# A change to a kernel

A Trainium2 kernel in raw Bass. Each change is traced through the code before it is run; then its result is given, and at the end why.

## The inputs

The reference program's inputs, by name, type and shape:

~~~text
x: float32 [256, 512]
src: int32 [8192]
dst: int32 [8192]
L0_gnn_W: float32 [512, 512]
L0_gnn_b: float32 [512]
L0_gnn_diffusion_weights: float32 [4]
L0_mix_w_qkv: float32 [1536, 512]
L0_mix_w_out: float32 [512, 512]
L0_mix_gamma: float32 [512]
L0_ffn_w_gating: float32 [512, 16]
L0_ffn_w1: float32 [16, 512, 64]
L0_ffn_w2: float32 [16, 64, 512]
L1_gnn_W1: float32 [512, 512]
L1_gnn_a_src1: float32 [8, 64]
L1_gnn_a_dst1: float32 [8, 64]
L1_gnn_b1: float32 [512]
L1_gnn_g1: float32 [512]
L1_gnn_beta1: float32 [512]
L1_gnn_W2: float32 [512, 512]
L1_gnn_a_src2: float32 [1, 512]
L1_gnn_a_dst2: float32 [1, 512]
L1_gnn_b2: float32 [512]
L1_gnn_g2: float32 [512]
L1_gnn_beta2: float32 [512]
L1_mix_W_qkv: float32 [512, 1536]
L1_mix_W_out: float32 [512, 512]
L1_mix_b_out: float32 [512]
L1_ffn_Wr: float32 [512, 8]
L1_ffn_br: float32 [8]
L1_ffn_W1: float32 [8, 512, 64]
L1_ffn_b1: float32 [8, 64]
L1_ffn_W2: float32 [8, 64, 512]
L1_ffn_b2: float32 [8, 512]
~~~

## The kernel

This version passes the check below. Parts that the changes do not touch are left out, as marked.

~~~python
import concourse.bass as bass
from concourse import mybir
from contextlib import ExitStack
def gps_two_layers(nc, A, out):
    f32, bf16, f32r = mybir.dt.float32, mybir.dt.bfloat16, mybir.dt.float32r
    i32, u32 = mybir.dt.int32, mybir.dt.uint32
    ALU, ACT, AX = mybir.AluOpType, mybir.ActivationFunctionType, mybir.AxisListType
    P = 128
    N, D = A["x"].shape
    T = N // P
    C = D // P
    EDGES = A["src"].shape[0]
    ET = EDGES // P
    H, HD = 8, 64
    STEPS = A["diffusion"].shape[0] - 1
# ... lines 16 to 26 left out
    with ctx:
        def sb(name, shape, dt=f32):
            return ctx.enter_context(nc.sbuf_tensor(name, shape, dt))
        def sem(name):
            return ctx.enter_context(nc.semaphore(name))
        UNIT, RAWS = 2 * D, 18
# ... lines 33 to 35 left out
        ORDER = ["k0", "q0", "v0", "gnn0", "out0", "w1t", "up0", "w2t", "down0",
                 "gat1", "k1", "q1", "v1", "out1", "gat2", "up1", "down1"]
        unit_of, units = {}, []
        for name in ORDER:
            unit_of[name] = len(units)
            parts = A[name].shape[1] * A[name].shape[2] // UNIT
            flat = A[name].rearrange("p c n -> p (c n)")
            units += [(name, flat[:, i * UNIT:(i + 1) * UNIT]) for i in range(parts)]
        U = len(units)
        class Weight:
            def __init__(self, name):
                self.first, self.width = unit_of[name], A[name].shape[2]
                self.units = A[name].shape[1] * self.width // UNIT
            def unit(self, c):
                return self.first + c * self.width // UNIT
            def at(self, c, c0=0, c1=None):
                o = c * self.width + c0
                n = (self.width if c1 is None else c1) - c0
                return raw[:, (self.first + o // UNIT) % RAWS, o % UNIT:o % UNIT + n]
            def low(self, c):
                o = c * self.width
                return raw_r[:, (self.first + o // UNIT) % RAWS, o % UNIT:o % UNIT + self.width]
# ... lines 58 to 66 left out
        row = {n: rows[:, i, :] for i, n in enumerate(row_names)}
# ... lines 68 to 76 left out
        before = sb("before", [P, P])
# ... lines 78 to 80 left out
        iota_bf = sb("iota_bf", [P, N], bf16)
        iota_f = sb("iota_f", [P, EXPERTS[0]])
        minus_half = sb("minus_half", [P, T])
        edges = sb("edges", [P, 2, ET])
        turn = sb("turn", [P, ET])
        radix = sb("radix", [P, ET])
        xa = sb("xa", [P, T, D])
        xb = sb("xb", [P, T, D])
        xn = sb("xn", [P, T, D])
        xT = sb("xT", [P, C, N])
        q = sb("q", [P, T, D])
        v = sb("v", [P, T, D])
        with nc.sbuf_tensor("xT_lo", [P, C, N], f32r) as xT_lo:
            pass
# ... lines 95 to 100 stand in the diff
        yT = sb("yT", [P, C, N])
        ctxbd = sb("ctxbd", [P, C, P])
        hr = sb("hr", [P, T, D])
        sums_i = hr[:, 0, :].bitcast(i32).rearrange("p (g n) -> p g n", g=2)
        sums = hr[:, 1, :].rearrange("p (g n) -> p g n", g=2)
        steps = sb("steps", [P, N + 1])
        both_hi = sb("both_hi", [P, 2, T * D], f32r)
        both_lo = sb("both_lo", [P, 2, T * D], f32r)
        high = [b[:, i, t * D:(t + 1) * D] for b in (both_hi, both_lo) for i in range(2) for t in range(T)]
        def square(b, i):
            return b[:, i, 0:T * N].rearrange("p (t n) -> p t n", t=T)
        walk_hi, walk_lo = square(both_hi, 0), square(both_lo, 0)
        inner_hi, inner_lo = square(both_hi, 1), square(both_lo, 1)
        reach = xn[:, 0, :].rearrange("p (t n) -> p t n", t=T)
# ... lines 115 to 128 left out
        x1g = xn
        A2 = 2 * H + 2
        wa = sb("wa", [P, C, A2])
        al = sb("al", [P, T, 2 * H])
# ... lines 133 to 165 left out
        bank = [ctx.enter_context(nc.psum_tensor(f"bank{i}", [P, 512], f32)) for i in range(8)]
        x_in, edges_in, small_in, b_down_in = [sem("x_in0"), sem("x_in1")], sem("edges_in"), sem("small_in"), sem("b_down_in")
        raw_in = [sem(f"raw_in{i}") for i in range(RAWS)]
        b_down_ready = sem("b_down_ready")
        selectors_ready = sem("selectors_ready")
        consts, iota_ready, iota_bf_ready = sem("consts"), sem("iota_ready"), sem("iota_bf_ready")
        var_ready, rstd_ready, xn_ready = sem("var_ready"), sem("rstd_ready"), sem("xn_ready")
        xT_full, xT_ready = sem("xT_full"), [sem("xT_ready0"), sem("xT_ready1")]
        k_full, kmax_ready, ekT_ready, ek_full, ek_ready = (sem(n) for n in
            ["k_full", "kmax_ready", "ekT_ready", "ek_full", "ek_ready"])
        q_full, q_shifted, q_exp, q_ready, qT_full, qT_ready = (sem(n) for n in
            ["q_full", "q_shifted", "q_exp", "q_ready", "qT_full", "qT_ready"])
        v_full, v_ready, ctx_full, ctx_ready = (sem(n) for n in
            ["v_full", "v_ready", "ctx_full", "ctx_ready"])
        yT_full, yT_ready, o_full, mix_ready = (sem(n) for n in
            ["yT_full", "yT_ready", "o_full", "mix_ready"])
        onehot_used, turn_ready, steps_ready = sem("onehot_used"), sem("turn_ready"), sem("steps_ready")
        onehot_ready, sums_full, countT_ready, count_full, linked_ready, count_ready = (sem(n) for n in
            ["onehot_ready", "sums_full", "countT_ready", "count_full", "linked_ready", "count_ready"])
        h_full, hr_ready, walk_rounded, walk_ready, twice_full = (sem(n) for n in
            ["h_full", "hr_ready", "walk_rounded", "walk_ready", "twice_full"])
        inner_made, inner_rounded, inner_ready, inner_full, reach_ready = (sem(n) for n in
            ["inner_made", "inner_rounded", "inner_ready", "inner_full", "reach_ready"])
        reached_full, sum_made, centred_ready, mix_scaled, xb_scaled = (sem(n) for n in
            ["reached_full", "sum_made", "centred_ready", "mix_scaled", "xb_scaled"])
        logits_full, shift_ready, gexp_ready, masks_ready, pos_full = (sem(n) for n in
            ["logits_full", "shift_ready", "gexp_ready", "masks_ready", "pos_full"])
        gate_ready, gateT_full, gateT_rounded, gateT_ready, spread_full = (sem(n) for n in
            ["gate_ready", "gateT_full", "gateT_rounded", "gateT_ready", "spread_full"])
        up_full, up_ready, gated, down_full = (sem(n) for n in
            ["up_full", "up_ready", "gated", "down_full"])
        wa_full, wa_ready, al_full, al_ready, alT_full, alT_rounded, alT_ready = (sem(n) for n in
            ["wa_full", "wa_ready", "al_full", "al_ready", "alT_full", "alT_rounded", "alT_ready"])
        src_full, max_ready, mT_full, mT_rounded, mT_ready, hx_full, hx_ready = (sem(n) for n in
            ["src_full", "max_ready", "mT_full", "mT_rounded", "mT_ready", "hx_full", "hx_ready"])
        dst_full, z_ready, max_full, shifted, exp_ready, weight_ready = (sem(n) for n in
            ["dst_full", "z_ready", "max_full", "shifted", "exp_ready", "weight_ready"])
        agg_full, y_ready, elu_exp, out_ready, stored = (sem(n) for n in
            ["agg_full", "y_ready", "elu_exp", "out_ready", "stored"])
        degree_ready = sem("degree_ready")
        kinv_ready, sign_loaded = sem("kinv_ready"), sem("sign_loaded")
        xn_less_one, sum_full = sem("xn_less_one"), sem("sum_full")
        waT_full, waT_ready = sem("waT_full"), sem("waT_ready")
        gate_copied = sem("gate_copied")
# ... lines 210 to 222 stand in the diff
        def half(b, i, n=N):
            return bank[b][:, i * n:(i + 1) * n]
        @block.sync
        def _(sp):
            for t in range(T):
                sp.dma_start(xa[:, t, :], A["x"][t * P:(t + 1) * P, :]).then_inc(x_in[t], 16)
            def load(u0, u1):
                for u in range(u0, u1):
                    if u >= RAWS:
                        sp.wait_ge(*last_read[units[u - RAWS][0]])
                    sp.dma_start(raw[:, u % RAWS, :], units[u][1]).then_inc(raw_in[u % RAWS], 16)
            load(0, 8)
            sp.dma_start(b_down1, A["b_down1"]).then_inc(b_down_in, 16)
            sp.dma_start(w_gate[:, :, :], A["gate"]).then_inc(small_in, 16)
            sp.dma_start(diffusion[:, :], A["diffusion"].partition_broadcast(P)).then_inc(small_in, 16)
            for n in row_names:
                sp.dma_start(row[n], A[n].partition_broadcast(P)).then_inc(small_in, 16)
            sp.dma_start(b_router[:, :], A["b_router"].partition_broadcast(P)).then_inc(small_in, 16)
            sp.dma_start(b_up1[:, :], A["b_up1"]).then_inc(small_in, 16)
            sp.dma_start(w_router[:, :, :], A["router"]).then_inc(small_in, 16)
            for a, n in enumerate(("a_src1", "a_dst1")):
                sp.dma_start(att1[:, a, :], A[n]).then_inc(small_in, 16)
# ... lines 245 to 251 stand in the diff
            sp.wait_ge(stored, 16 * T)
        SMALLS = 16 * (2 + len(row_names) + 7)
        @block.gpsimd
        def _(pool):
            n = [0]
            def then(ins):
                n[0] += 1
                ins.then_inc(pool_step, 1)
                pool.wait_ge(pool_step, n[0])
            def fill(dst, base, pattern, cm):
                then(nc.gpsimd.affine_select(out=dst, in_=dst.bitcast(f32), compare_op=ALU.not_equal, fill=1.0,
                                             base=base, pattern=pattern, channel_multiplier=cm))
            nc.gpsimd.iota(iota_i[:, :], pattern=[[1, N]], base=0, channel_multiplier=0).then_inc(iota_ready, 1)
            then(nc.gpsimd.memset(minus_half[:, :], -0.5))
            then(nc.gpsimd.memset(ident[:, :], 0.0))
            fill(ident[:, :], 0, [[-1, P]], 1)
            then(nc.gpsimd.memset(stacked[:, :, :].bitcast(f32), 0.0))
            then(nc.gpsimd.memset(b_down[:, :].bitcast(f32), 0.0))
# ... lines 270 to 276 left out
            then(nc.gpsimd.memset(headmask[:, :, :], 0.0))
# ... lines 278 to 280 left out
            then(nc.gpsimd.memset(ones[:, :], 1.0))
            then(nc.gpsimd.affine_select(out=before[:, :], in_=ones[:, :], compare_op=ALU.is_gt, fill=0.0,
                                         base=0, pattern=[[1, P]], channel_multiplier=-1))
            for a in range(2):
                then(nc.gpsimd.tensor_tensor(attblk[:, :, a * H:(a + 1) * H], headmask[:, :, :],
# ... lines 286 to 289 left out
                nc.gpsimd.tensor_tensor(rstd[:, t:t + 1], veps[:, t:t + 1], minus_half[:, t:t + 1], ALU.pow)\
                    .then_inc(rstd_ready, 1)
                pool.wait_ge(mix_scaled, t + 1)
                nc.gpsimd.tensor_tensor(mixed[:, t, :], mixed[:, t, :], x_rows[:, t, :], ALU.add).then_inc(mix_ready, 1)
            roots(2)
            pool.wait_ge(masks_ready, 1)
            then(nc.gpsimd.memset(spread[:, :, :, :].bitcast(f32), 0.0))
            for p in (0, LOW):
                fill(spread[p:p + EXPERTS[0], :, :, :], 0, [[-2, 8], [-1, 2], [0, FF]], 1)
            then(nc.gpsimd.memset(pick[:, :, :].bitcast(f32), 0.0))
            fill(pick[0:2 * H, :, :], 0, [[-1, 2 * H], [0, P]], 1)
            low = pick[LOW:LOW + 2 * H, :, :]
            nc.gpsimd.affine_select(out=low, in_=low.bitcast(f32), compare_op=ALU.not_equal,
# ... lines 303 to 310 stand in the diff
                                        row["b1"].rearrange("p (h n) -> p h n", h=H), ALU.add).then_inc(hx_biased, 1)
# ... lines 312 to 319 stand in the diff
        @block.scalar
        def _(act):
            def copy(dst, src):
                return nc.scalar.activation(dst, src, ACT.Copy)
            def xT_part(i, b):
                act.wait_ge(xT_full, T * i + 1)
                if i:
                    act.wait_ge(*xT_read[i])
                copy(xT[:, :, 0:P], bank[b][:, :].rearrange("p (c n) -> p c n", c=C)).then_inc(xT_ready[0], 1)
            def mix_exps(L, parts=range(C)):
                for m in parts:
                    act.wait_ge(kmax_ready, 2 * L + m // 2 + 1)
                    if L:
                        act.wait_ge(yT_full, 2)
                    nc.scalar.activation(ekT[:, m, :], half(4 + m // 2, m % 2), ACT.Exp,
                                         bias=kmax[:, m:m + 1], accum_out=ksum[:, m:m + 1]).then_inc(ekT_ready, 1)
# ... lines 336 to 339 left out
            def mix_v(L, banks, tiles=range(T)):
                for t in tiles:
                    act.wait_ge(v_full, 2 * L + t + 1)
                    if L:
                        act.wait_ge(ctx_full, 1)
                    copy(v[:, t, :], bank[banks[t]][:, :]).then_inc(v_ready, 1)
            def yT_part(L, banks, parts=range(2)):
                for j in parts:
                    act.wait_ge(yT_full, 2 * L + j + 1)
                    if L:
                        act.wait_ge(o_full, 2)
                    copy(yT[:, 2 * j:2 * j + 2, :], bank[banks[j]][:, :].rearrange("p (c n) -> p c n", c=2))\
# ... lines 352 to 356 left out
            def elu(g, tiles=range(T)):
                for t in tiles:
                    act.wait_ge(y_ready, T * g + t + 1)
                    nc.scalar.activation(g_b[:, t, :], g_a[:, t, :], ACT.Exp).then_inc(elu_exp, 1)
            def walk_high():
                act.wait_ge(degree_ready, 1)
                act.wait_ge(linked_ready, 2)
                for t in range(T):
                    nc.scalar.activation(walk_hi[:, t, :], linked[:, t, :].bitcast(f32), ACT.Copy,
                                         scale=degree[:, t:t + 1]).then_inc(walk_rounded, 1)
            def inner_high():
                for t in range(T):
                    act.wait_ge(inner_made, t + 1)
                    copy(inner_hi[:, t, :], inner[:, t, :]).then_inc(inner_rounded, 1)
            def gateT_part(L, b):
                act.wait_ge(gateT_full, L + 1)
                copy(gateT[0:EXPERTS[L], :], bank[b][0:EXPERTS[L], 0:N]).then_inc(gateT_rounded, 1)
                if L:
                    act.wait_ge(gateT_rounded, L + 1)
                    copy(gateT[2 * LOW:2 * LOW + EXPERTS[1], :], gateT[0:EXPERTS[1], :].bitcast(f32))\
# ... lines 377 to 383 left out
            for a, n in enumerate(("src", "dst")):
                nc.scalar.dma_start(edges_i[:, a, :], A[n].rearrange("(p j) -> p j", p=P)).then_inc(edges_in, 16)
# ... lines 386 to 395 left out
            for t in range(T):
                act.wait_ge(ek_full, t + 1)
                copy(ek[:, t, :], bank[4 + t][:, :]).then_inc(ek_ready, 1)
            for j in range(2):
                act.wait_ge(qT_full, j + 1)
                copy(qT[:, 2 * j:2 * j + 2, :], bank[4 + j][:, :].rearrange("p (c n) -> p c n", c=2))\
# ... lines 402 to 404 left out
            copy(count[:, :, :], bank[3][:, :].rearrange("p (c n) -> p c n", c=T)).then_inc(count_ready, 1)
            inner_high()
            for t in range(T):
                act.wait_ge(centred_ready, t + 1)
                act.wait_ge(rstd_ready, T + t + 1)
                nc.scalar.activation(mixed[:, t, :], mixed[:, t, :], ACT.Copy, scale=rstd[:, t:t + 1])                    .then_inc(mix_scaled, 1)
            xT_part(1, 4)
            act.wait_ge(waT_full, 1)
            copy(waT, bank[0][0:2 * H, :]).then_inc(waT_ready, 1)
            act.wait_ge(wa_full, 1)
            copy(wa[:, :, 0:2 * H], bank[6][:, 0:C * A2].rearrange("p (c n) -> p c n", c=C)[:, :, 0:2 * H])
            copy(wa[:, 0, 2 * H:A2], bank[6][:, 2 * H:A2]).then_inc(wa_ready, 1)
            def weight_high(w, c, slot):
                act.wait_ge(*arrived(w.unit(c)))
                copy(high[slot], w.at(c)).then_inc(w_high, 1)
# ... lines 420 to 425 left out
            def hx_part(t):
                act.wait_ge(hx_full, t + 1)
                copy(hx[:, t, :, 0:HD], bank[2 + t][:, :].rearrange("p (h n) -> p h n", h=H)).then_inc(hx_ready, 1)
            def alT_part(g, b):
                k = (2 * H, 2)[g]
                act.wait_ge(alT_full, g + 1)
                copy(alT[0:k, :], bank[b][0:k, 0:N]).then_inc(alT_rounded, 1)
# ... lines 433 to 437 left out
            def edge_logits(j):
                act.wait_ge(dst_full, j + 1)
                for s in range(T):
                    for h in range(2):
                        hh = 2 * j + h
                        nc.scalar.activation(logit[:, s, hh, :], half((0, 6)[j % 2], h), ACT.Identity,
                                             bias=al[:, s, hh:hh + 1]).then_inc(z_ready, 1)
            act.wait_ge(inner_full, T)
            for c in range(C):
                weight_high(Weight("gat1"), c, c)
            for c in range(C):
                weight_high(Weight("q1"), c, 4 + c)
            xT_part(2, 4)
            def xT_high_part(t):
                act.wait_ge(xT_ready[t], 3)
                copy(xT_hi[:, :, t * P:(t + 1) * P], xT[:, :, t * P:(t + 1) * P]).then_inc(xT_high, 1)
# ... lines 454 to 464 stand in the diff
            act.wait_ge(al_ready, 1)
            act.wait_ge(down_full, 2)
            edge_logits(0)
            edge_logits(1)
            exp_weights(0)
            edge_logits(2)
            exp_weights(1)
            edge_logits(3)
            exp_weights(2)
            mix_exps(1, (0, 1))
            exp_weights(3)
            mix_exps(1, (2, 3))
            mix_q(1)
# ... lines 478 to 491 stand in the diff
                nc.scalar.activation(qT[:, m, :], half(4 + m // 2, m % 2), ACT.Copy,
                                     scale=kinv[:, m:m + 1]).then_inc(qT_ready, 1)
            act.wait_ge(ctx_full, 2)
            for r in range(2):
                p0, p1 = r * HD, (r + 1) * HD
                copy(ctxbd[p0:p1, :, p0:p1], bank[3][p0:p1, :].rearrange("p (m n) -> p m n", m=C)[:, :, p0:p1])\
                    .then_inc(ctx_ready, 1)
            alT_part(1, 7)
            act.wait_ge(al_full, 2)
            copy(al[:, :, 0:2], bank[7][:, N:N + T * 2].rearrange("p (t a) -> p t a", t=T))\
                .then_inc(al_ready, 1)
            act.wait_ge(al_ready, 2)
            act.wait_ge(src_full, 5)
            for s in range(T):
                nc.scalar.activation(logit[:, s, 0, :], half(3, 0), ACT.Identity,
                                     bias=al[:, s, 0:1]).then_inc(z_ready, 1)
            act.wait_ge(mT_full, 2)
            copy(mT[0:1, :], bank[6][0:1, 0:N]).then_inc(mT_rounded, 1)
# ... lines 510 to 513 left out
            elu(1)
# ... lines 515 to 525 left out
        def _(dve):
# ... lines 527 to 563 left out
            def xT_part(i, b):
                dve.wait_ge(xT_full, T * i + 2)
                if i:
                    dve.wait_ge(*xT_read[i])
                V.tensor_copy(xT[:, :, P:2 * P], bank[b][:, :].rearrange("p (c n) -> p c n", c=C))\
                    .then_inc(xT_ready[1], 1)
            def k_max(L, parts=range(2)):
                for j in parts:
                    dve.wait_ge(k_full, 2 * L + j + 1)
# ... lines 573 to 578 left out
            def q_max(L, t, b):
                dve.wait_ge(q_full, 2 * L + t + 1)
# ... lines 581 to 603 left out
            def context(b):
                dve.wait_ge(ekT_ready, 4)
                go(V.reciprocal(kinv[:, :], ksum[:, :]))
                settle()
                dve.wait_ge(ctx_full, 1)
                dve.wait_ge(consts, 1)
                for r in range(2):
                    p0, p1 = r * HD, (r + 1) * HD
                    src = bank[b][p0:p1, :].rearrange("p (m n) -> p m n", m=C)[:, :, p0:p1]
                    V.tensor_tensor(ctxbd[p0:p1, :, p0:p1], src, bc(kinv[p0:p1, :], [HD, C, HD]), ALU.mult)\
                        .then_inc(ctx_ready, 1)
            def weight_low(w, c, slot, count):
                dve.wait_ge(w_high, count)
                V.tensor_tensor(w.low(c), w.at(c), high[slot].bitcast(f32), ALU.subtract).then_inc(w_low, 1)
            def gates(L, b, pb):
# ... lines 619 to 685 left out
                else:
                    go(V.tensor_reduce(poss[:, :, 0:E], pos.rearrange("p t (a e) -> p t e a", a=2), AX.X, ALU.add))
                    settle()
                    for a, m in enumerate((m1, m2)):
# ... lines 690 to 723 left out
            for t in range(T):
                norm_rows(0, xn[:, t, :], xa[:, t, :], t)
# ... lines 726 to 797 left out
            context(6)
# ... lines 799 to 839 left out
            def mixture(t):
                dve.wait_ge(o_full, t + 1)
# ... lines 842 to 860 left out
            norm_rows(2, xn[:, 0, :], xb[:, 0, :], 0)
            norm_rows(2, xn[:, 1, :], xb[:, 1, :], 1)
# ... lines 863 to 876 left out
            for c in range(C):
                weight_low(Weight("gat1"), c, c, 0 + c + 1)
            for c in range(C):
                weight_low(Weight("q1"), c, 4 + c, 4 + c + 1)
            dve.wait_ge(xT_full, 4)
            def xT_low_part(t):
                cols = slice(t * P, (t + 1) * P)
                dve.wait_ge(xT_ready[t], 3)
# ... lines 885 to 887 left out
            for t in range(T):
# ... lines 889 to 893 left out
                norm_rows(3, xn[:, t, :], xa[:, t, :], t)
# ... lines 895 to 905 left out
            for j in range(4):
# ... lines 907 to 910 left out
                for h in range(2):
                    for t in range(T):
                        if h or t:
                            go(ins)
                        ins = V.tensor_tensor_reduce(out=junk[j % 2][:, 2 * h + t, :], in0=half(PAIR[j], h),
                                                     in1=far[:, t, :], scale=1.0, scalar=-BIG, op0=ALU.add, op1=ALU.max,
                                                     accum_out=mx[:, t, 2 * j + h:2 * j + h + 1])
                ins.then_inc(max_ready, 1)
            dve.wait_ge(max_ready, 4)
            dve.wait_ge(al_ready, 1)
            go(V.tensor_tensor(mx[:, :, :], mx[:, :, :], al[:, :, H:2 * H], ALU.add))
# ... lines 922 to 924 left out
            go(V.tensor_tensor(less[:, :, 0:H], al[:, :, H:2 * H], mx[:, :, :], ALU.subtract))
            V.scalar_tensor_tensor(less[:, :, H:2 * H], al[:, :, H:2 * H], SLOPE, mx[:, :, :],
                                   ALU.mult, ALU.subtract).then_inc(max_ready, 1)
            go(V.tensor_scalar(al_slope[:, :, :], al[:, :, 0:H], SLOPE, None, ALU.mult))
# ... lines 929 to 969 left out
            def normal(g, t):
                dve.wait_ge(rstd_ready, T * (4 + g) + t + 1)
                V.scalar_tensor_tensor(g_a[:, t, :], g_a[:, t, :], rstd[:, t:t + 1], row[("beta1", "beta2")[g]],
                                       ALU.mult, ALU.add).then_inc(y_ready, 1)
            def positive(g, acc, t):
                dve.wait_ge(y_ready, T * g + t + 1)
# ... lines 976 to 1000 left out
            dve.wait_ge(xn_less_one, 1)
            positive(0, x1g, 0)
            normal(0, 1)
            negative(0, x1g, 0).then_inc(xn_ready, 1)
            positive(0, x1g, 1)
            negative(0, x1g, 1).then_inc(xn_ready, 1)
# ... lines 1007 to 1009 left out
            for t in range(T):
                go(V.tensor_tensor_reduce(out=junk[0][:, t, :], in0=half(2, 0), in1=far[:, t, :],
                                          scale=1.0, scalar=-BIG, op0=ALU.add, op1=ALU.max, accum_out=mx[:, t, 0:1]))
            dve.wait_ge(al_ready, 2)
            settle()
            go(V.tensor_tensor(mx[:, :, 0:1], mx[:, :, 0:1], al[:, :, 1:2], ALU.add))
# ... lines 1016 to 1032 left out
            def rows_ready(t):
                dve.wait_ge(hx_full, 2 + t + 1)
                V.tensor_tensor(h2[:, t, :], bank[5 - t][:, :], row["b2"], ALU.add).then_inc(hx_ready, 1)
            rows_ready(0)
            go(V.scalar_tensor_tensor(mixed[:, :, :], x1g[:, :, :], -1.0, xa[:, :, :], ALU.add, ALU.add))
# ... lines 1038 to 1058 left out
            def scaled(t):
# ... lines 1060 to 1062 left out
                V.scalar_tensor_tensor(g_a[:, t, :], g_a[:, t, :], mx[:, t, 3:4], row["beta2"],
                                       ALU.mult, ALU.add).then_inc(y_ready, 1)
            def summed(t):
                settle()
                dve.wait_ge(o_full, 2 + t + 1)
# ... lines 1068 to 1079 left out
            norm_rows(6, xn[:, 0, :], xb[:, 0, :], 0)
            summed(1)
            norm_rows(6, xn[:, 1, :], xb[:, 1, :], 1)
# ... lines 1083 to 1090 left out
        def _(pe):
# ... lines 1092 to 1098 left out
            def weights_in(w):
                for u in range(w.first, w.first + w.units):
                    pe.wait_ge(*arrived(u))
            def xT_made(i, src, banks, tiles=range(T)):
                for t in tiles:
                    pe.wait_ge(xn_ready, T * i + t + 1)
                    for c in range(C):
                        ins = nc.tensor.transpose(bank[banks[t]][:, c * P:(c + 1) * P], src[:, t, c * P:(c + 1) * P],
                                                  ident[:, :])
                    ins.then_inc(xT_full, 1)
            def rows_of(name, banks, full, i, tiles=range(T)):
                w = Weight(name)
                for t in tiles:
                    pe.wait_ge(xT_ready[t], i + 1)
                    for c in range(C):
                        if t == 0:
                            pe.wait_ge(*arrived(w.unit(c)))
                        ins = mm(bank[banks[t]][:, :], xT_at(c, t), w.at(c), start=c == 0, stop=c == C - 1)
                    ins.then_inc(full, 1)
            def k_of(name, full, i, parts=range(C), chunks=range(C)):
                w = Weight(name)
                for t in range(T):
                    pe.wait_ge(xT_ready[t], i + 1)
                for m in parts:
                    for c in chunks:
                        pe.wait_ge(*arrived(w.unit(c)))
                        ins = mm(half(4 + m // 2, m % 2), w.at(c, m * P, (m + 1) * P), xT_at(c),
                                 start=c == 0, stop=c == C - 1)
                    if m % 2 and C - 1 in chunks:
                        ins.then_inc(full, 1)
            def ek_made(L, banks):
                for t in range(T):
                    for m in range(C):
                        ins = nc.tensor.transpose(bank[banks[t]][:, m * P:(m + 1) * P], ekT[:, m, t * P:(t + 1) * P],
                                                  ident[:, :])
                    ins.then_inc(ek_full, 1)
            def qT_made(banks):
                for j in range(2):
                    for m in (2 * j, 2 * j + 1):
                        for t in range(T):
                            o = (m % 2) * N + t * P
# ... lines 1140 to 1150 stand in the diff
                    if m % 2:
                        ins.then_inc(yT_full, 1)
            def attn_out(name, t, part=range(C)):
                w = Weight(name)
                weights_in(w)
                for m in part:
                    ins = mm(bank[t][:, :], yT[:, m, t * P:(t + 1) * P], w.at(m), start=m == 0,
                             stop=m == C - 1)
                return ins
            def selected(dst, selector, rows):
                return mm(dst, selector, rows, start=True, stop=True)
            def positions(L, b):
                E2 = 2 * EXPERTS[L]
                E = EXPERTS[L]
# ... lines 1165 to 1185 left out
            def up(name, m0, m1, part=range(C)):
                w = Weight(name)
                weights_in(w)
                for m in range(m0, m1):
                    for c in part:
                        ins = mm(half(m // 2, m % 2), w.at(c, m * P, (m + 1) * P), xT_at(c),
                                 start=c == 0, stop=c == C - 1)
                    if m % 2 and C - 1 in part:
                        ins.then_inc(up_full, 1)
            def down(name, t, dst, k, L, opened, part=None):
                w = Weight(name)
                cols = slice(t * P, (t + 1) * P)
                for m in part or range(k):
                    if t == 0:
                        pe.wait_ge(gated, 4 * L + m // 2 + 1)
                        pe.wait_ge(*arrived(w.unit(m)))
                    ins = mm(dst, hid[:, m, cols], w.at(m), start=m == 0 and not opened, stop=m == k - 1)
                if m == k - 1:
                    ins.then_inc(down_full, 1)
            SPLIT = {"gat1": (0, w_low, 0), "q1": (4, w_low, 4), "v1": (0, v_low, 0)}
            def rows_split(name, dst, t, chunks=range(C)):
                w, (slot, low_ready, count) = Weight(name), SPLIT[name]
                cols = slice(t * P, (t + 1) * P)
                pe.wait_ge(xT_low, t + 1)
                for c in chunks:
                    pe.wait_ge(low_ready, count + c + 1)
                    mm(dst, xT_hi[:, c, cols], high[slot + c], start=c == 0, stop=False)
                    mm(dst, xT_hi[:, c, cols], w.low(c), start=False, stop=False)
                    ins = mm(dst, xT_lo[:, c, cols], high[slot + c], start=False, stop=c == C - 1)
                return ins
            def narrow_rows(dst, w, i):
                for t in range(T):
                    pe.wait_ge(xT_ready[t], i + 1)
                return product(dst, w, xT_at, C)
            def logits(b, L, i, tiles=range(T)):
                E = EXPERTS[L]
                for t in tiles:
                    pe.wait_ge(xT_ready[t], i + 1)
                    ins = product(bank[b][:, N + t * E:N + (t + 1) * E], lambda c: xT_at(c, t),
                                  lambda c: (w_router if L else w_gate)[:, c, 0:E], C)
                if t == T - 1:
                    ins.then_inc(logits_full, 1)
            def attention_weights(b, kc):
                w = Weight("w2t")
                weights_in(w)
                o = kc * A2 + 2 * H
                return product(bank[b][:, o:o + 2], lambda m: w.at(m, kc * P, (kc + 1) * P), lambda m: att2[:, :, m], C)
# ... lines 1233 to 1238 left out
            xT_made(0, xn, (0, 1), (0,))
            xT_made(0, xn, (0, 1), (1,))
            idle_turns(2, 6)
            k_of("k0", k_full, 0)
# ... lines 1243 to 1254 left out
            rows_of("q0", (0, 1), q_full, 0)
            counts(20, 40)
            rows_of("v0", (6, 7), v_full, 0)
# ... lines 1258 to 1266 left out
            context(6)
# ... lines 1268 to 1278 left out
            attention_weights(6, 0)
# ... lines 1280 to 1288 left out
            attn_out("out0", 0, range(0, 2))
# ... lines 1290 to 1292 left out
            attn_out("out0", 0, range(2, C)).then_inc(o_full, 1)
            attn_out("out0", 1, range(0, 2))
            pe.wait_ge(inner_ready, 2)
            linked_times(7, inner_hi, inner_lo, inner_full)
            attn_out("out0", 1, range(2, C)).then_inc(o_full, 1)
# ... lines 1298 to 1300 left out
                product(bank[2 + t][:, :], lambda s: reach[:, s, t * P:(t + 1) * P], lambda s: hr[:, s, :], T)\
                    .then_inc(reached_full, 1)
            pe.wait_ge(consts, 2)
            pe.wait_ge(centred_ready, 1)
            w1t = Weight("w1t")
            weights_in(w1t)
            for m in range(C):
                ins = mm(bank[0][0:2 * H, :], attblk[:, m, :], w1t.at(m), start=m == 0, stop=m == C - 1)
            ins.then_inc(waT_full, 1)
            xT_made(1, xn, (4, 5), (0,))
            xT_made(1, xn, (4, 5), (1,))
            logits(7, 0, 1, (0,))
            pe.wait_ge(waT_ready, 1)
            for kc in range(C):
# ... lines 1315 to 1325 stand in the diff
            up("up0", 6, 7)
            pe.wait_ge(selectors_ready, 1)
            gate_spread(0, (4, 5, 7, 6))
            up("up0", 7, 8)
            down("down0", 0, bank[0][:, :], 8, 0, False)
            down("down0", 1, bank[1][:, :], 8, 0, False, range(0, 5))
            xT_made(2, xn, (4, 1), (0,))
            down("down0", 1, bank[1][:, :], 8, 0, False, range(5, 8))
            def node_rows(g, b, i):
                k, o = ((2 * H, 0), (2, 2 * H))[g]
                narrow_rows(bank[b][0:k, 0:N], lambda c: wa[:, c, o:o + k], i).then_inc(alT_full, 1)
            def node_terms(g, b):
                k = (2 * H, 2)[g]
                for t in range(T):
                    dst, cols = bank[b][:, N + t * k:N + (t + 1) * k], slice(t * P, (t + 1) * P)
                    ins = mm(dst, alT[0:LOW + k, cols], pick[0:LOW + k, 0:k, 0], start=True, stop=True)
# ... lines 1342 to 1373 stand in the diff
                broadcast((0, 6)[j % 2], 2 * j, mT, dst_full)
                broadcast((1, 7)[j % 2], H + 2 * j, mT, max_full)
# ... lines 1376 to 1383 stand in the diff
            target_rows(3)
# ... lines 1385 to 1391 stand in the diff
                pe.wait_ge(shifted, 2 * u + 6)
                for t in range(T):
                    for h in range(4 * u, 4 * u + 4):
                        o = (h % 4) * (HD + 1)
                        ins = product(bank[AGG[t][u]][:, o:o + HD + 1],
                                      lambda s: logit[:, s, h, t * P:(t + 1) * P], lambda s: hx[:, s, h, :], T)
# ... lines 1398 to 1404 stand in the diff
            pe.wait_ge(v_ready, 3)
            ek_made(1, (2, 3))
# ... lines 1407 to 1420 stand in the diff
            pe.wait_ge(qT_ready, 2 + C)
            pe.wait_ge(ctx_ready, 4)
            mm(bank[5][:, :], xT_at(0, 0), gat2.at(0), start=True, stop=False)
            pe.wait_ge(alT_ready, 2)
            for a in range(2):
                ins = selected(half((2, 3)[a], 0), pick[0:LOW + 2, a, :], alT[0:LOW + 2, :])
            ins.then_inc(src_full, 1)
            node_terms(1, 7)
            mm(bank[5][:, :], xT_at(1, 0), gat2.at(1), start=False, stop=False)
            pe.wait_ge(max_ready, 6)
            for t in range(T):
                ins = nc.tensor.transpose(bank[6][0:1, t * P:(t + 1) * P], mz[:, t, 0:1], ident[:, :])
            ins.then_inc(mT_full, 1)
            for c in (2, 3):
                ins = mm(bank[5][:, :], xT_at(c, 0), gat2.at(c), start=False, stop=c == 3)
# ... lines 1436 to 1438 left out
            rows_of("gat2", (5, 4), hx_full, 3, (1,))
# ... lines 1440 to 1444 left out
            pe.wait_ge(hx_ready, 4)
# ... lines 1446 to 1451 left out
            for t in range(T):
                attn_out("out1", t).then_inc(o_full, 1)
            idle_turns(4, 8)
            xT_made(4, xn, (3, 4), (0,))
            idle_turns(4, 16)
            logits(5, 1, 4, (0,))
            xT_made(4, xn, (3, 4), (1,))
            idle_turns(6, 6)
            logits(5, 1, 4, (1,))
            up("up1", 0, 1)
            up("up1", 1, 2, (0, 1))
            positions(1, 6)
            up("up1", 1, 2, (2, 3))
            up("up1", 2, 3, (0, 1, 2))
            gate_rows(1, 7)
            up("up1", 2, 3, (3,))
            up("up1", 3, C, (0, 1))
            gate_spread(1, (2, 5))
            up("up1", 3, C, (2, 3))
# ... lines 1471 to 1484 left out
def kernel(**inputs):
# ... lines 1486 to 1499 left out
    arrays = {
        "x": a["x"], "src": a["src"], "dst": a["dst"],
        "k0": _chunks(wk0), "q0": _chunks(wq0), "v0": _chunks(wv0),
        "gnn0": _chunks(a["L0_gnn_W"]), "out0": _chunks(a["L0_mix_w_out"].T),
        "b_gnn0": a["L0_gnn_b"], "diffusion": a["L0_gnn_diffusion_weights"], "gamma0": a["L0_mix_gamma"],
        "gate": _chunks(a["L0_ffn_w_gating"]), "up0": experts_in(a["L0_ffn_w1"]),
        "down0": experts_out(a["L0_ffn_w2"]),
        "gat1": _chunks(a["L1_gnn_W1"]), "w1t": _chunks(a["L1_gnn_W1"].T),
        "gat2": _chunks(a["L1_gnn_W2"]), "w2t": _chunks(a["L1_gnn_W2"].T),
        "a_src1": column(a["L1_gnn_a_src1"]), "a_dst1": column(a["L1_gnn_a_dst1"]),
        "a_src2": column(a["L1_gnn_a_src2"]), "a_dst2": column(a["L1_gnn_a_dst2"]),
        "b1": a["L1_gnn_b1"], "g1": a["L1_gnn_g1"], "beta1": a["L1_gnn_beta1"],
        "b2": a["L1_gnn_b2"], "g2": a["L1_gnn_g2"], "beta2": a["L1_gnn_beta2"],
        "k1": _chunks(wk1), "q1": _chunks(wq1), "v1": _chunks(wv1),
# ... lines 1514 to 1526 left out
~~~

## The check

Each version is built for the chip and then run in the instruction-level simulator with its race detector on. The run must end, and the outputs must be finite and agree with the reference within bounds. A version can fail by a data race, a semaphore race, a deadlock, NaN or inf, wrong values, a read of memory that it has not written, or a refusal by the build. The simulator fills memory that was never written with NaN and refuses most reads of bytes that still belong to an earlier tile. The race detector takes semaphore waits and drains, with what follows from them, as order. Queue order serves between TensorE's matmuls and transposes, except in the row-tile case below; on another engine it does not order a compute instruction's write after an earlier compute instruction's read, whatever the distance. It also counts as data races, when nothing orders them, two engines on one PSUM bank and 32-partition quadrant, reads included; two matmuls from different row tiles of one tiling mode into one bank and quadrant; and two Pool instructions in which different Q7 cores both read or both write the same 16 partitions, the cores being counted from each operand's start partition. A wait on an engine's compute instruction covers its earlier compute instructions. Most reads of SBUF or PSUM bytes last written under another tensor's name are refused, padding included.

## Change 1, to the kernel above

~~~diff
--- before.py
+++ after.py
@@ -95,6 +95,7 @@
         ek = sb("ek", [P, T, D])
         ekT = sb("ekT", [P, C, N])
         qT = ekT
+        att_rows = ekT[:, :, :].rearrange("p (a c) n -> p a (c n)", a=2)
         waT = ekT[0:2 * H, 0:2, :].rearrange("p c n -> p (c n)")
         with nc.sbuf_tensor("xT_hi", [P, C, N], f32r) as xT_hi:
             pass
@@ -210,13 +211,16 @@
         w_high, w_low, v_low = sem("w_high"), sem("w_low"), sem("v_low")
         hx_biased = sem("hx_biased")
         xT_high, xT_low = sem("xT_high"), sem("xT_low")
+        att_rows_in, wa_products, wa_summed, v_high = (sem(n) for n in
+            ["att_rows_in", "wa_products", "wa_summed", "v_high"])
         dve_step, pool_step = sem("dve_step"), sem("pool_step")
         xT_read = {1: (h_full, 2), 2: (up_full, 4), 3: (v_full, 4), 4: (hx_full, 4)}
         last_read = {"k0": (k_full, 2), "q0": (q_full, 2), "v0": (v_full, 2), "gnn0": (h_full, 2),
-                     "out0": (o_full, 2), "w1t": (waT_full, 1), "w2t": (wa_full, 3),
+                     "out0": (o_full, 2), "w1t": (waT_full, 1), "w2t": (wa_full, 1),
                      "up0": (up_full, 4), "down0": (down_full, 2), "gat1": (hx_full, 2),
                      "k1": (k_full, 4), "q1": (q_full, 4), "v1": (v_full, 4), "out1": (o_full, 4),
                      "gat2": (hx_full, 4)}
+        PIECES = [(c, a) for c in range(1, C) for a in range(2)]
         def arrived(u):
             return raw_in[u % RAWS], 16 * (u // RAWS + 1)
         block = ctx.enter_context(nc.Block())
@@ -245,7 +249,12 @@
             for a, n in enumerate(("a_src2", "a_dst2")):
                 sp.dma_start(att2[:, a, :], A[n]).then_inc(small_in, 16)
             load(8, 18)
-            load(18, U)
+            load(18, 30)
+            sp.wait_ge(wa_full, 1)
+            for a, n in enumerate(("a_src2", "a_dst2")):
+                sp.dma_start(att_rows[:, a, :], A[n].rearrange("p c -> (p c)").partition_broadcast(P))\
+                    .then_inc(att_rows_in, 16)
+            load(30, U)
             for t in range(T):
                 sp.wait_ge(out_ready, t + 1)
                 sp.dma_start(out[t * P:(t + 1) * P, :], xa[:, t, :]).then_inc(stored, 16)
@@ -303,8 +312,16 @@
                                     fill=1.0, base=0, pattern=[[-1, 2 * H], [0, P]], channel_multiplier=1)\
                 .then_inc(selectors_ready, 1)
             roots(3)
-            pool.wait_ge(xT_full, 6)
-            nc.gpsimd.tensor_scalar(xn[:, :, :], xn[:, :, :], -1.0, None, ALU.add).then_inc(xn_less_one, 1)
+            pool.wait_ge(att_rows_in, 32)
+            w = Weight("gat2")
+            for i, (c, a) in enumerate(PIECES):
+                pool.wait_ge(*arrived(w.unit(c)))
+                if i > 1:
+                    pool.wait_ge(wa_summed, i - 1)
+                nc.gpsimd.tensor_tensor(v[:, i % 2, :].rearrange("p (c n) -> p c n", c=C),
+                                        w.at(c).rearrange("p (c n) -> p c n", c=C),
+                                        att_rows[:, a, :].rearrange("p (n c) -> p c n", c=C), ALU.mult)\
+                    .then_inc(wa_products, 1)
             for t in range(T):
                 pool.wait_ge(hx_ready, t + 1)
                 nc.gpsimd.tensor_tensor(hx[:, t, :, 0:HD], hx[:, t, :, 0:HD],
@@ -312,8 +329,12 @@
             w = Weight("v1")
             for c in range(C):
                 pool.wait_ge(*arrived(w.unit(c)))
-                then(nc.gpsimd.tensor_copy(high[c], w.at(c)))
+                nc.gpsimd.tensor_copy(high[c], w.at(c)).then_inc(v_high, 1)
+            for c in range(C):
+                pool.wait_ge(v_high, c + 1)
                 nc.gpsimd.tensor_tensor(w.low(c), w.at(c), high[c].bitcast(f32), ALU.subtract).then_inc(v_low, 1)
+            pool.wait_ge(xT_full, 6)
+            nc.gpsimd.tensor_scalar(xn[:, :, :], xn[:, :, :], -1.0, None, ALU.add).then_inc(xn_less_one, 1)
             roots(4)
             roots(5)
             roots(6)
@@ -454,11 +475,17 @@
             xT_high_part(0)
             hx_part(0)
             xT_high_part(1)
-            act.wait_ge(wa_full, 2)
-            copy(wa[:, 1, 2 * H:A2], bank[7][:, A2 + 2 * H:2 * A2]).then_inc(wa_ready, 1)
+            def piece_sums(i0, i1):
+                for i in range(i0, i1):
+                    c, a = PIECES[i]
+                    act.wait_ge(wa_products, i + 1)
+                    nc.scalar.activation(v[:, i % 2, :], v[:, i % 2, :], ACT.Copy,
+                                         accum_out=wa[:, c, 2 * H + a:2 * H + a + 1]).then_inc(wa_summed, 1)
+            piece_sums(0, 2)
             alT_part(0, 6)
+            piece_sums(2, len(PIECES))
             act.wait_ge(al_full, 1)
-            copy(al[:, :, :], bank[4][:, N:N + T * 2 * H].rearrange("p (t n) -> p t n", t=T)).then_inc(al_ready, 1)
+            copy(al[:, :, :], bank[2][:, N:N + T * 2 * H].rearrange("p (t n) -> p t n", t=T)).then_inc(al_ready, 1)
             act.wait_ge(mT_full, 1)
             copy(mT[0:2 * H, :], bank[2][0:2 * H, 0:N]).then_inc(mT_rounded, 1)
             hx_part(1)
@@ -478,14 +505,11 @@
             mix_v(1, (2, 4), (0,))
             elu(0, (0,))
             mix_v(1, (2, 4), (1,))
+            elu(0, (1,))
             for t in range(T):
                 act.wait_ge(ek_full, 2 + t + 1)
                 copy(ek[:, t, :], bank[2 + t][:, :]).then_inc(ek_ready, 1)
-            elu(0, (1,))
             xT_part(3, 0)
-            act.wait_ge(wa_full, 3)
-            copy(wa[:, 2:C, 2 * H:A2], bank[7][:, 0:C * A2].rearrange("p (c n) -> p c n", c=C)[:, 2:C, 2 * H:A2])\
-                .then_inc(wa_ready, 1)
             act.wait_ge(kinv_ready, 1)
             for m in range(C):
                 act.wait_ge(qT_full, 2 + m // 2 + 1)
@@ -1140,11 +1164,12 @@
                             ins = nc.tensor.transpose(bank[banks[j]][:, o:o + P], q[:, t, m * P:(m + 1) * P],
                                                       ident[:, :])
                     ins.then_inc(qT_full, 1)
-            def context(b):
-                for m in range(C):
+            def context(b, parts=range(C)):
+                for m in parts:
                     cols = slice(m * P, (m + 1) * P)
                     ins = product(bank[b][:, cols], lambda t: ek[:, t, cols], lambda t: v[:, t, cols], T)
-                ins.then_inc(ctx_full, 1)
+                if C - 1 in parts:
+                    ins.then_inc(ctx_full, 1)
             def yT_made(L, banks):
                 for m in range(C):
                     ins = mm(half(banks[m // 2], m % 2), ctxbd[:, m, :], qT[:, m, :], start=True, stop=True)
@@ -1315,11 +1340,9 @@
                 ins = nc.tensor.transpose(bank[6][:, kc * A2:kc * A2 + 2 * H], waT[:, kc * P:(kc + 1) * P],
                                           ident[0:2 * H, 0:2 * H])
             ins.then_inc(wa_full, 1)
+            logits(7, 0, 1, (1,))
             pe.wait_ge(sum_made, 2)
-            pe.wait_ge(xT_ready[1], 2)
-            up("up0", 0, 1)
-            logits(7, 0, 1, (1,))
-            up("up0", 1, 4)
+            up("up0", 0, 4)
             positions(0, 7)
             up("up0", 4, 6)
             gate_rows(0, 6)
@@ -1342,32 +1365,32 @@
                 ins.then_inc(al_full, 1)
             rows_split("gat1", bank[2][:, :], 0).then_inc(hx_full, 1)
             xT_made(2, xn, (4, 1), (1,))
-            attention_weights(7, 1).then_inc(wa_full, 1)
+            rows_split("q1", bank[5][:, :], 0, (0, 1))
             node_rows(0, 6, 2)
-            rows_split("q1", bank[5][:, :], 0, (0, 1))
             PAIR = (0, 1, 6, 7)
             def broadcast(b, row, rows, full):
                 for h in range(2):
                     ins = selected(half(b, h), pick[:, row + h, :], rows[0:LOW + 2 * H, :])
                 ins.then_inc(full, 1)
+            rows_split("q1", bank[5][:, :], 0, (2, 3)).then_inc(q_full, 1)
             pe.wait_ge(alT_ready, 1)
-            pe.wait_ge(wa_ready, 2)
             for j in range(2):
                 broadcast(PAIR[j], 2 * j, alT, src_full)
-            rows_split("q1", bank[5][:, :], 0, (2, 3)).then_inc(q_full, 1)
+            rows_split("gat1", bank[3][:, :], 1, (0,))
             broadcast(PAIR[2], 4, alT, src_full)
-            rows_split("gat1", bank[3][:, :], 1, (0,))
+            rows_split("gat1", bank[3][:, :], 1, (1,))
             broadcast(PAIR[3], 6, alT, src_full)
-            rows_split("gat1", bank[3][:, :], 1, (1,))
-            node_terms(0, 4)
+            pe.wait_ge(hx_ready, 1)
+            node_terms(0, 2)
             rows_split("gat1", bank[3][:, :], 1, (2, 3)).then_inc(hx_full, 1)
+            k_of("k1", k_full, 2, (0,))
             pe.wait_ge(al_ready, 1)
             pe.wait_ge(max_ready, 5)
             pe.wait_ge(hx_ready, 1)
             for t in range(T):
                 ins = nc.tensor.transpose(bank[2][0:2 * H, t * P:(t + 1) * P], less[:, t, :], ident[:, :])
             ins.then_inc(mT_full, 1)
-            k_of("k1", k_full, 2, (0,), range(0, 2))
+            k_of("k1", k_full, 2, (1,), range(0, 2))
             def target_rows(j):
                 if j >= 2:
                     pe.wait_ge(shifted, 2 * (j - 2) + 2)
@@ -1376,8 +1399,7 @@
             pe.wait_ge(mT_ready, 1)
             target_rows(0)
             target_rows(1)
-            k_of("k1", k_full, 2, (0,), range(2, C))
-            k_of("k1", k_full, 2, (1,))
+            k_of("k1", k_full, 2, (1,), range(2, C))
             target_rows(2)
             pe.wait_ge(q_shifted, 3)
             k_of("k1", k_full, 2, (2,))
@@ -1385,7 +1407,6 @@
             k_of("k1", k_full, 2, (3,))
             pe.wait_ge(hx_ready, 2)
             rows_split("q1", bank[3][:, :], 1).then_inc(q_full, 1)
-            rows_split("v1", bank[2][:, :], 0).then_inc(v_full, 1)
             AGG = ((0, 6), (1, 7))
             def aggregate(u):
                 pe.wait_ge(weight_ready, 4 * u + 4)
@@ -1398,7 +1419,9 @@
                     ins.then_inc(agg_full, 1)
             pe.wait_ge(hx_biased, 2)
             aggregate(0)
+            rows_split("v1", bank[2][:, :], 0, (0,))
             aggregate(1)
+            rows_split("v1", bank[2][:, :], 0, (1, 2, 3)).then_inc(v_full, 1)
             pe.wait_ge(ekT_ready, 8)
             rows_split("v1", bank[4][:, :], 1).then_inc(v_full, 1)
             pe.wait_ge(q_shifted, 4)
@@ -1407,14 +1430,13 @@
             pe.wait_ge(q_ready, 4)
             pe.wait_ge(v_ready, 4)
             qT_made((4, 5))
+            pe.wait_ge(y_ready, 1)
+            xT_made(3, x1g, (0, 1), (0,))
             pe.wait_ge(ek_ready, 4)
-            context(3)
-            pe.wait_ge(y_ready, 2)
-            xT_made(3, x1g, (0, 1), (0,))
-            attention_weights(7, 2)
+            context(3, range(0, 2))
             xT_made(3, x1g, (0, 1), (1,))
-            attention_weights(7, 3).then_inc(wa_full, 1)
-            pe.wait_ge(wa_ready, 3)
+            context(3, range(2, C))
+            pe.wait_ge(wa_summed, len(PIECES))
             node_rows(1, 7, 3)
             gat2 = Weight("gat2")
             weights_in(gat2)
~~~

### Trace

1. The diff, in order:
 - `att_rows`: an fp32 view of `ekT`, [128, 2, 512].
 - Four new semaphores, `last_read["w2t"]` now `(wa_full, 1)`, and `PIECES`.
 - SP: `load(18, 30)`, wait `wa_full` 1, two broadcast DMAs, `load(30, U)`.
 - Pool: six products into `v`; the v1 split becomes two loops; `xn` minus one moves later.
 - ACT: `piece_sums` into `wa`; `al` is read from bank 2; `elu(0, (1,))` moves before the `ek` copies; the late `wa` copies go.
 - PE: `context` takes parts; `logits` tile 1 moves up; `attention_weights(7, ..)` goes; q1, gat1, k1, v1, node terms and layer-1 context are reordered.

2. Shapes. Code such as `half` (N = 256) and `hx` (8 heads of 64) gives D = 512, C = 4, T = 2. `ekT` is [128, 4, 256], so `"p (a c) n -> p a (c n)"` gives two rows of 512. The DMA source is flattened as p*4+c, and Pool reads `"p (n c) -> p c n"`, element n*4+c, at position (c, n). If `column` puts vector element c*128+p at [p, c], as `att2[:, :, m]` against transposed chunks requires, this is vector element c*128+n, matching column c*128+n of `w.at(c)`. The row sum over 512 columns is `wa[:, c, 2H+a]`, the same product that w2t gave. Values agree.

3. Are `ekT` bytes free for the DMA? SP waits `wa_full` 1, set on the last transpose of `waT`. PE's layer-0 reads of `ekT`/`qT` come earlier in PE order, and PE waited `waT_ready` for ACT's write. The Trainium skill's DMA page says only the full count shows landing; Pool waits 32 for two increments of 16, so both have landed. The name is `ekT` throughout.

4. Ring of 18 slots. Units: k0 0, q0 2, v0 4, gnn0 6, out0 8, w1t 10, up0 12-15, w2t 16-17, down0 18-21, gat1 22, k1 24, q1 26, v1 28, out1 30, gat2 32-33, up1 34-35, down1 36-37.
 `load(18, 30)` needs reads of units 0-11, the last being `waT_full` 1, before `wa_full` 1. Thus k1, q1 and v1 do not wait for the new DMAs. Units 30-33 wait `up_full` 4. Units 34-35 replace w2t, whose only remaining read, `attention_weights(6, 0)`, precedes the transpose that raises `wa_full` to 1. Units 36-37 wait `down_full` 2. None waits for Pool's pieces, so no cycle starts at SP.

5. Pool pieces: (1,0), (1,1), (2,0), (2,1), (3,0), (3,1). Piece 0 waits unit 32 and writes `v[:, 0]`; piece 1 writes `v[:, 1]`; piece 2 waits `wa_summed` 1; piece 5 waits 4, which frees slot 1 after piece 3. ACT sums piece i after `wa_products` i+1. The cycle is sound on both slots. The layer-0 PE reads of `v` precede `wa_full` 1, reached through `att_rows_in`. Whether another name aliases `v` would lie in the omitted lines.

6. Could layer-1 `mix_v` overwrite `v` while the last sum still reads it? Both are ACT instructions, so queue order alone is not enough. ACT's `al` copy follows the sums; PE waits `al_ready` 1, later computes v1 and raises `v_full` to 3, and ACT waits `v_full` 3. That chain orders it. Likewise `mix_exps(1)` writes `ekT` after ACT has waited `wa_products` 6, covering Pool's reads of `att_rows`.

7. Progress: ACT's `piece_sums(0, 2)` stands after `hx_part(0)` and before `alT_part(0, 6)`. Pool needs only roots(3), the DMAs and gat2. PE reaches hx tile 0 without Pool's pieces. Pool then waits `hx_ready` 1 and 2; tile 1 comes after the `mT` copy, which needs `al_ready`, and that needs only all six sums. No loop closes.

8. `wa` readers. `node_rows(0)` reads columns 0:16, disjoint from the new accumulator columns 16:18. `node_rows(1)` waits `wa_summed` 6; that also covers ACT's earlier write of `wa[:, 0, 16:18]`. The removed `wa_ready` waits guarded bank 7 and later columns. Bank 7 now has no attention product; its layer-0 gating reads end before the down products from `m = 4` on.

9. Bank 2 for `al`: rows of gat1 tile 0 fill it, ACT copies them, and the new `pe.wait_ge(hx_ready, 1)` precedes `node_terms(0, 2)`. ACT reads columns 256:288; PE meanwhile writes banks 3 and 4. `al_ready` 1 stands before the `less` transposes into bank 2. This closes the collision rule that the Trainium skill's PSUM page gives per bank and quadrant.

10. k1: part 0 fills bank 4 half 0 completely after `xT_ready` is 3, so ACT's read of the bank-4 transposes is over. Part 1 starts later in half 1, where clearing bits no longer hurts half 0; its chunks 2-3 continue it and raise `k_full` to 3. Parts 2 and 3 keep `q_shifted` 3 before bank 5.

11. Moved `logits(7, 0, 1, (1,))` waits `xT_ready[1]` 2 itself, so `up("up0", 0, 4)` has both tiles, and `sum_made` 2 still guards banks 0 and 1.

12. v1 split: `high[0..3]` were gat1's; `hx_ready` 2 follows `hx_full` 2, after PE's last read. Each low write waits `v_high` c+1, covering the copy that wrote `high[c]` and read `w.at(c)`. Bank 2 receives v1 chunk 0 after `mT_ready`; aggregates use banks 0, 1, 6, 7, so the open group survives. `xn` minus one waits `xT_full` 6 and stays before roots(4).

13. Layer-1 tail: `y_ready` drops from 2 to 1. Is bank 0 free? `xT_made(3)` tile 0 waits `xn_ready` 7, raised by `negative(0, x1g, 0)`, issued after `normal(0, 1)`, so DVE's aggregate reads lie behind it. Tile 1 waits `xn_ready` 8. `context` parts (0,1) then (2,3) follow `ek_ready` 4 and raise `ctx_full` once. `elu(0, (1,))` before the `ek` copies needs `y_ready` 2, which no printed wait makes depend on `ek`. `ek` overlays `xT_lo`, whose last reads precede `v_full` 4 and `ek_full`.

14. Operands: Pool touches SBUF only; ACT's accumulator output is [128, 1] in SBUF. No printed line leaves a fault. The riskiest access is the reuse of `v` and `ekT`, closed by the `wa_summed`, `wa_products` and `al_ready` chain. A pass is forecast, with hidden aliases as the remaining doubt.

Verdict before the run: it passes the check (chance of passing: 82 in 100).

### Result

The version passed the check. It also gave the right result on a Trainium2 chip.

## Why change 1 passed

A near version failed with a data race:

~~~text
PsumBankConflict: PSUM bank conflict (core 0): Activation READ(bank4) and the earlier PE WRITE(bank4) both use PSUM bank 4, partitions 0-31, and nothing orders them: the earlier instruction is PE instruction #361 and engine Activation is only synchronized with PE instructions through #351.
Prior Instruction I-1945 :  PE Matmult wait:S[raw_in7]>=32 out=[dt.float32@bank4_set:[[512, 128], [1, 256]]] in=[dt.float32@xT_set+768:[[1024, 128], [1, 256]], dt.float32@raw_set+7680:[[18432, 128], [1, 128]]] start_tensor_calc=False stop_tensor_calc=True tile_size=(128, 128) tile_position=(0, 0) 
[cut]
~~~

From that version to this one:

~~~diff
--- before.py
+++ after.py
@@ -486,5 +486,5 @@
             piece_sums(2, len(PIECES))
             act.wait_ge(al_full, 1)
-            copy(al[:, :, :], bank[4][:, N:N + T * 2 * H].rearrange("p (t n) -> p t n", t=T)).then_inc(al_ready, 1)
+            copy(al[:, :, :], bank[2][:, N:N + T * 2 * H].rearrange("p (t n) -> p t n", t=T)).then_inc(al_ready, 1)
             act.wait_ge(mT_full, 1)
             copy(mT[0:2 * H, :], bank[2][0:2 * H, 0:N]).then_inc(mT_rounded, 1)
@@ -1381,5 +1381,6 @@
             rows_split("gat1", bank[3][:, :], 1, (1,))
             broadcast(PAIR[3], 6, alT, src_full)
-            node_terms(0, 4)
+            pe.wait_ge(hx_ready, 1)
+            node_terms(0, 2)
             rows_split("gat1", bank[3][:, :], 1, (2, 3)).then_inc(hx_full, 1)
             k_of("k1", k_full, 2, (0,))
~~~

In the kernel before the change, `node_terms(0, 4)` wrote bank 4, ACT copied `al` from it, and `pe.wait_ge(al_ready, 1)` stood before the first k1 product into that bank. The change moves `k_of("k1", k_full, 2, (0,))` ahead of that wait. It holds because `al` moves too: `node_terms(0, 2)` writes bank 2 and ACT reads `bank[2][:, N:N + T * 2 * H]`. PE then writes banks 3 and 4, and its next bank 2 writes, the `less` transposes, follow `al_ready` 1. The added `pe.wait_ge(hx_ready, 1)` keeps `node_terms` behind ACT's copy of gat1 tile 0 from bank 2.

The near version kept bank 4. The message's PE write has `xT_set+768` and `raw_set+7680`, which is k1 part 0, chunk 3 (unit 25, slot 7, wait 32), into columns 0 to 255. Ten matmuls follow the last node term: six in gat1 chunks 2 and 3, four in k1 part 0. That matches #351 plus 10 = #361. The ACT read is not identified beyond bank 4; it is likely the `al` copy, released by `al_full` at #351. Its columns 256 to 287 are disjoint from the write, yet the check's rule and the Trainium skill's PSUM page count bank and quadrant, not address. The near version on a chip: not run.

The trace in hindsight. The forecast was right. Step 9 decided it: `al` in bank 2, `hx_ready` 1 before the node terms, `al_ready` 1 before the transposes, PE on banks 3 and 4 between. Step 10 did not mention that k1 part 0 had moved ahead of `al_ready`.

Step 7 is false where it says `al_ready` "needs only all six sums": the copy also stands behind `act.wait_ge(al_full, 1)`, hence PE's node terms. Its "Pool needs only roots(3), the DMAs and gat2" is also too narrow: pieces 2 to 5 wait `wa_summed`, and for pieces 4 and 5 the awaited sums stand behind `alT_part(0, 6)`, hence PE's `node_rows(0, 6, 2)`. The conclusion of no loop stands.

Step 5 left aliases of `v` open, and step 13 rested partly on left-out DVE lines for the end of the aggregate reads; the pass shows no race or deadlock there. Step 14 called the reuse of `v` and `ekT` riskiest, while the near run broke at bank 4.

To carry over. When a product is moved ahead of a wait on another engine's copy out of PSUM, check whether that wait guarded the product's bank, even if the columns are disjoint. If the copied data moves to another bank, check the readers before it and the next writer after it.
